# A change to a kernel

A Trainium2 kernel in raw Bass. Each change is traced through the code before it is run; then its result is given, and at the end why.

## The inputs

From the reference program:

~~~python
kernel_name = 'mk_decoder_postln_d1_seqx_r2_33f22c'
~~~

The reference program's inputs, by name, type and shape:

~~~text
x: float32 [8, 100, 512]
ctx_1024: float32 [8, 722, 512]
L0_attn_key: float32 [1024, 4, 512]
L0_attn_value: float32 [1024, 4, 512]
L0_attn_u_w: float32 [1024, 512]
L0_attn_u_b: float32 [1024]
L0_attn_v_w: float32 [1024, 512]
L0_attn_v_b: float32 [1024]
L0_attn_o_w: float32 [512, 1024]
L0_attn_o_b: float32 [512]
L0_attn_pos: float32 [8, 1023]
L0_attn_zero: float32 [8, 1]
L0_attn_neg: float32 [8, 1023]
L0_xattn_Wq: float32 [512, 512]
L0_xattn_bq: float32 [512]
L0_xattn_Wk: float32 [512, 512]
L0_xattn_bk: float32 [512]
L0_xattn_Wv: float32 [512, 512]
L0_xattn_bv: float32 [512]
L0_xattn_Wo: float32 [512, 512]
L0_xattn_bo: float32 [512]
L0_ffn_W1: float32 [8, 2048, 512]
L0_ffn_W2: float32 [8, 512, 2048]
L0_ffn_Wr: float32 [8, 512]
~~~

## The kernel

This version passes the check below. Parts that the changes do not touch are left out, as marked.

~~~python
import numpy as np
import concourse.bass as bass
from concourse import mybir
F32 = mybir.dt.float32
F32R = mybir.dt.float32r
I32 = mybir.dt.int32
ALU = mybir.AluOpType
ACT = mybir.ActivationFunctionType
AX = mybir.AxisListType.X
P = 128
N, L, D = 8, 100, 512
T = N * L
HT = T // 2
KD = D // P
TILES = -(-T // P)
FULL = T // P
LAST = T - FULL * P
F1 = 2 * D
MH = F1 // P
BS = P // N
AH, AD = 16, 32
HB = AH * L // 2
G4 = AH // 4
E, DFF = 8, 2048
CAP = 256
CT = CAP // P
PASSES = -(-T // CAP)
# ... lines 28 to 34 stand in the diff
ORDER = [(1, 0), (1, 1), (2, 0), (1, 2), (2, 1), (1, 3), (2, 2), (2, 3)]
PER = len(ORDER)
W1_PIECE = [ORDER.index((1, q)) for q in range(4)]
W2_PIECE = [ORDER.index((2, q)) for q in range(4)]
EXTRA = 2
def rows(t):
    return min(P, T - t * P)
def decoder_layer(nc, x_tok, x_feat, pieces, ffn_pieces, u_b, v_b, o_b, mix_taps, bq, bk, bv_bo,
                  router_w, out):
    routed = nc.dram_tensor("routed", (BLOCKS * CAP, D), F32, kind="Internal").ap()
    expert_out = nc.dram_tensor("expert_out", (BLOCKS * CAP, D), F32, kind="Internal").ap()
    top = [-(-nc.sbuf_base // 64) * 64]
    def sb(name, shape, dt=F32, offset=None):
        if offset is None:
            offset = top[0]
            top[0] += -(-int(np.prod(shape[1:])) * 4 // 32) * 32
        return nc.alloc_sbuf_tensor_at(name, list(shape), dt, offset=offset)
    FEAT = KD * T * 4
    raw = [sb(f"raw{i}", [P, 2048]) for i in range(RING)]
    whi = [sb(f"whi{i}", [P, 2048], F32R) for i in range(RING)]
    wlo = [sb(f"wlo{i}", [P, 2048], F32R) for i in range(RING)]
# ... lines 56 to 69 left out
    x2_feat = sb("x2_feat", [P, KD, T], F32, region_a)
# ... lines 71 to 93 left out
    x2_hi = sb("x2_hi", [P, TILES, D], F32R, region_a + FEAT)
    x2_lo = sb("x2_lo", [P, TILES, D], F32R, region_a + FEAT + TILES * D * 4)
# ... lines 96 to 107 left out
    ones = sb("ones", [P, P])
    before = sb("before", [P, P])
# ... lines 110 to 119 left out
    wr = sb("wr", [P, KD, E])
    lower = sb("lower", [P, E, E])
    first_row = sb("first_row", [P, E])
    valid = sb("valid", [P, TILES, 1])
# ... lines 124 to 133 left out
    row2 = sb("row2", [P, TILES], I32)
    gate1 = sb("gate1", [P, TILES])
    gate2 = sb("gate2", [P, TILES])
    assert top[0] <= nc.sbuf_usable_end, top[0]
    router_top = [region_c]
    def sb_router(name, shape, dt=F32):
        o = router_top[0]
        router_top[0] += -(-int(np.prod(shape[1:])) * 4 // 32) * 32
        assert router_top[0] <= region_c + 2 * FEAT
        return sb(name, shape, dt, o)
    S3 = [P, TILES, E]
    logits = sb_router("logits", S3)
    lg_exp = sb_router("lg_exp", S3)
    prob = sb_router("prob", S3)
    t_a = sb_router("t_a", S3)
    rank = sb_router("rank", S3)
    pick1 = sb_router("pick1", S3)
    pick2 = sb_router("pick2", S3)
    sel = sb_router("sel", [P, TILES + 1, E], F32R)
    place = sb_router("place", S3)
# ... lines 154 to 160 stand in the diff
    place0 = sb_router("place0", [P, TILES])
    bank = nc.alloc_psum_tensor("bank", [P, 8, 512], F32)
    def sem(name):
        return nc.alloc_semaphore(name)
    x_in, small_in, o_bias_in, bias2_in = sem("x_in"), sem("small_in"), sem("o_bias_in"), sem("bias2_in")
    xt_in = [sem(f"xt_in{c}") for c in range(3)]
    v0_in, v0_hi, v0_lo = sem("v0_in"), sem("v0_hi"), sem("v0_lo")
    consts = sem("consts")
    w_in = [sem(f"w_in{i}") for i in range(RING)]
    w_hi, w_lo = sem("w_hi"), sem("w_lo")
    sq_done, rms_done, diag_done = sem("sq_done"), sem("rms_done"), sem("diag_done")
    scale_mm, scale_row_done = sem("scale_mm"), sem("scale_row_done")
    xf_hi_done, xf_lo_done, mix_done = sem("xf_hi_done"), sem("xf_lo_done"), sem("mix_done")
    u_mm, u_scaled, u_act = sem("u_mm"), sem("u_scaled"), sem("u_act")
    v_mm, v_biased, v_act = sem("v_mm"), sem("v_biased"), sem("v_act")
    y_mm, y_gated, y_hi, y_lo = sem("y_mm"), sem("y_gated"), sem("y_hi"), sem("y_lo")
    half_bias, res1 = sem("half_bias"), sem("res1")
    o_mm, r1_done, var1, std1, x1_done = sem("o_mm"), sem("r1_done"), sem("var1"), sem("std1"), sem("x1_done")
    x1t_mm, x1t_hi, x1t_lo = sem("x1t_mm"), sem("x1t_hi"), sem("x1t_lo")
    kq_mm, kq_done = sem("kq_mm"), sem("kq_done")
    res2 = sem("res2")
    va_mm, va_done = sem("va_mm"), sem("va_done")
    s_mm, s_read, s_max, s_sub, s_exp, s_total = (sem(s) for s in
                                                ("s_mm", "s_read", "s_max", "s_sub", "s_exp", "s_total"))
    s_norm = [sem(f"s_norm{r}") for r in range(2)]
    pt_mm, pt_done, pv_mm = sem("pt_mm"), sem("pt_done"), sem("pv_mm")
    at_hi, at_lo = sem("at_hi"), sem("at_lo")
    o2_mm, r2_done, var2, std2, x2_done = sem("o2_mm"), sem("r2_done"), sem("var2"), sem("std2"), sem("x2_done")
    x2t_mm, x2t_done, lg_mm = sem("x2t_mm"), sem("x2t_done"), sem("lg_mm")
    lg_shift, lg_exped, sel_done, rank_mm = sem("lg_shift"), sem("lg_exped"), sem("sel_done"), sem("rank_mm")
    slot_done, x2_hi_done, x2_lo_done = sem("slot_done"), sem("x2_hi_done"), sem("x2_lo_done")
    rows_ready, blocks_ready = sem("rows_ready"), sem("blocks_ready")
    zero_set, zeroed, scattered = sem("zero_set"), sem("zeroed"), sem("scattered")
    block_begun = sem("block_begun")
    defined, all_out = sem("defined"), sem("all_out")
    xg_in = sem("xg_in")
    xgt_mm, xgt_hi, xgt_lo = sem("xgt_mm"), sem("xgt_hi"), sem("xgt_lo")
    g1_mm, h_act, h_split_hi, h_split = sem("g1_mm"), sem("h_act"), sem("h_split_hi"), sem("h_split")
    g2_mm, y_read, y_out = sem("g2_mm"), sem("y_read"), sem("y_out")
    pick_in = [[sem(f"pick_in{t}_{c}") for c in range(2)] for t in range(TILES)]
    norm2, norm3 = sem("norm2"), sem("norm3")
    var3, std3, out_ready, out_done = sem("var3"), sem("std3"), sem("out_ready"), sem("out_done")
    dve_step = sem("dve_step")
    V_ORDER = [0, 4, 5, 6, 1, 2, 3]
    X_PARTS = [(slice(0, 2), slice(0, HT)), (slice(2, KD), slice(0, HT)), (slice(0, KD), slice(HT, T))]
    def v_bank(g, t):
        return 4 + (TILES + t) % 4 if g else (4 + t) % 8
    def released(i):
        if i < FIRST:
            return {U0: (u_mm, 8), V0: (v_mm, TILES), U1: (u_mm, 16), V1: (v_mm, 2 * TILES),
                    O0: (o_mm, TILES), O1: (o_mm, TILES), WK: (kq_mm, 8), CTX0: (va_mm, N // 2),
                    CTX1: (va_mm, N), WQ: (kq_mm, 16), WV: (va_mm, N), WO: (o2_mm, TILES)}[i]
        return expert_piece_released(0, i - FIRST)
    def expert_piece_released(g, j):
        back = 1 if isinstance(j, int) and j < 0 else 0
        which, q = ORDER[j % PER]
        if which == 1:
            return g1_mm, (g - back) * 8 + 2 * q + 2
        return g2_mm, (g - back) * 4 + q + 1
    bc = lambda ap, shape: ap.broadcast_to(list(shape))
    def heads8(a, n, r):
        return a[:, n % 2, r * HB:(r + 1) * HB].rearrange("l (h s) -> l h s", s=L)
    with nc.Block() as block:
        @block.sync
        def _(sp):
            def load_piece(i):
                if i >= RING:
                    sp.wait_ge(w_lo, i - RING + 1)
# ... lines 229 to 238 left out
            sp.dma_start(x[:, 0:FULL, :], x_tok[0:FULL * P].rearrange("(t p) d -> p t d", p=P)).then_inc(x_in, 16)
            sp.dma_start(x[0:LAST, FULL, :], x_tok[FULL * P:T]).then_inc(x_in, 16)
# ... lines 241 to 246 left out
            sp.dma_start(wr[:], router_w).then_inc(small_in, 16)
# ... lines 248 to 252 left out
            for g in range(E):
                sp.dma_start(routed[g * CAP:(g + 1) * CAP].rearrange("(n p) d -> p n d", p=P),
                             bc(zeros[:].unsqueeze(1), [P, CT, D])).then_inc(zeroed, 16)
# ... lines 256 to 262 left out
            def load_expert_pieces(g):
                for j in range(EXTRA, PER + EXTRA):
# ... lines 265 to 268 left out
                    src = ffn_pieces[bass.ds((g & (E - 1)) * PER + j, 1)].rearrange("a p n -> (a p) n")
# ... lines 270 to 273 left out
                sp.dma_start(raw[i % RING][:], ffn_pieces[j]).then_inc(w_in[i % RING], 16)
            sp.wait_ge(blocks_ready, 1)
            blocks = sp.value_load(n_blocks[0:1, 0:1], min_val=E, max_val=BLOCKS)
            sp.wait_ge(zeroed, 16 * E)
            with sp.Fori(E - 1, blocks) as g:
                sp.dma_start(routed[bass.ds(g * CAP, CAP)].rearrange("(n p) d -> p n d", p=P),
                             bc(zeros[:].unsqueeze(1), [P, CT, D])).then_inc(zeroed, 16)
            for j in range(RING, PER + EXTRA):
                i = FIRST + j
                sp.wait_ge(w_lo, i - RING + 1)
                sp.dma_start(raw[i % RING][:], ffn_pieces[j]).then_inc(w_in[i % RING], 16)
            with sp.Fori(1, blocks) as g:
                load_expert_pieces(g)
            for t in range(TILES):
                sp.wait_ge(out_ready, t + 1)
                sp.dma_start(out[t * P:t * P + rows(t)], x[0:rows(t), t, :]).then_inc(out_done, 16)
            sp.wait_ge(out_done, 16 * TILES)
        @block.gpsimd
        def _(pool):
            pool.memset(ident[:], 0.0).then_inc(consts, 1)
# ... lines 294 to 300 stand in the diff
            pool.iota(first_row[:], [[CAP, E]], base=0, channel_multiplier=0,
                      allow_small_or_imprecise_dtypes=True).then_inc(consts, 1)
            pool.iota(slots[:], [[1, CAP]], base=1, channel_multiplier=0,
                      allow_small_or_imprecise_dtypes=True).then_inc(consts, 1)
            pool.wait_ge(consts, 10)
            pool.affine_select(out=ident[:], in_=ident[:], compare_op=ALU.not_equal, fill=1.0, base=0,
                               pattern=[[-1, P]], channel_multiplier=1).then_inc(consts, 1)
            pool.affine_select(out=before[:], in_=before[:], compare_op=ALU.is_gt, fill=0.0, base=0,
# ... lines 309 to 316 stand in the diff
            pool.wait_ge(o_bias_in, 16)
            pool.tensor_scalar(o_bias[:], o_bias[:], 0.5, None, ALU.mult).then_inc(half_bias, 1)
            pool.wait_ge(half_bias, 1)
            pool.wait_ge(sq_done, TILES)
            pool.wait_ge(mix_done, 1)
            for t in range(TILES):
                a = x[0:rows(t), t, :]
                pool.tensor_tensor(a, a, o_bias[0:rows(t)], ALU.add).then_inc(res1, 1)
            pool.wait_ge(bias2_in, 16)
            pool.wait_ge(x1t_mm, TILES)
            for r, ts in ((P, slice(0, FULL)), (LAST, slice(FULL, TILES))):
                a = x[0:r, ts, :]
                pool.tensor_tensor(a, a, bc(att_bias[0:r, 1:2, :], a.shape), ALU.add).then_inc(res2, 1)
            for n in range(N):
                for r in range(2):
                    pool.wait_ge(s_max, 2 * n + r + 1)
                    s = heads8(probs, n, r)
                    pool.tensor_tensor(s, s, bc(row_max[:, n % 2, 8 * r:8 * r + 8].unsqueeze(2), [L, 8, L]),
                                       ALU.subtract).then_inc(s_sub, 1)
                pool.wait_ge(s_total, n + 1)
                pool.tensor_tensor(s, s, bc(row_sum[:, n % 2, 8:16].unsqueeze(2), [L, 8, L]), ALU.mult)\
                    .then_inc(s_norm[1], 1)
            pool.wait_ge(w_lo, WO)
            for i in (WO, FIRST, FIRST + 1):
# ... lines 341 to 351 stand in the diff
            pool.wait_ge(zeroed, blocks * 16 + 16)
            pool.sem_inc(defined, 1)
            pool.wait_ge(defined, 1)
            for t in range(TILES):
                for to in (row1, row2):
                    pool.indirect_dma_start(
                        out=routed, out_offset=bass.IndirectOffsetOnAxis(ap=to[0:rows(t), t:t + 1], axis=0),
                        in_=x[0:rows(t), t, :], in_offset=None).then_inc(scattered, 16)
            pool.wait_ge(scattered, 32 * TILES)
            with pool.Fori(1, blocks) as g:
                pool.wait_ge(xgt_mm, g * 2)
                pool.dma_start(xg[:], routed[bass.ds(g * CAP, CAP)].rearrange("(s p) d -> p s d", p=P))\
                    .then_inc(xg_in, 16)
            pool.wait_ge(y_out, blocks * 16)
            pool.sem_inc(all_out, 1)
            pool.wait_ge(all_out, 1)
            def pick(written):
                for t in range(TILES):
                    for c, frm in enumerate((row1, row2)):
                        pool.indirect_dma_start(
                            out=picked[0:rows(t), t, c, :], out_offset=None, in_=written,
                            in_offset=bass.IndirectOffsetOnAxis(ap=frm[0:rows(t), t:t + 1], axis=0))\
                            .then_inc(pick_in[t][c], 16)
            with pool.If(blocks < E + 1):
                pick(expert_out[0:E * CAP])
# ... lines 377 to 379 left out
        def _(act):
# ... lines 381 to 389 left out
            def v_silu(g, t):
                act.wait_ge(v_biased, TILES * g + (V_ORDER.index(t) if g == 0 else t) + 1)
                act.activation(v_tok[0:rows(t), t, :], v_tok[0:rows(t), t, :], ACT.Silu).then_inc(v_act, 1)
# ... lines 393 to 408 left out
            act.wait_ge(consts, 15)
            act.wait_ge(x_in, 32)
            for t in range(TILES):
                r = rows(t)
# ... lines 413 to 445 left out
            act.wait_ge(consts, 15)
            for t in range(TILES):
                r = rows(t)
# ... lines 449 to 462 left out
            for i in range(8):
                kq(i)
                if i < TILES:
                    r = rows(i)
# ... lines 467 to 494 left out
            exp_of(1, 1)
            for n in range(N):
                turned(n, 1)
                attended_hi(n)
                if n + 1 < N:
                    turned(n + 1, 0)
                if n + 2 < N:
                    exp_of(n + 2, 0)
                    exp_of(n + 2, 1)
                if n == N // 2:
                    split_hi(WO)
            split_hi(FIRST)
            split_hi(FIRST + 1)
            def x2_out_of_psum(t):
                r = rows(t)
                act.wait_ge(x2t_mm, t + 1)
                act.activation(x2_feat[:, :, t * P:t * P + r],
                               bank[:, 4 + t % 2, :].rearrange("p (k c) -> p k c", k=KD)[:, :, 0:r],
                               ACT.Copy).then_inc(x2t_done, 1)
            def normalise(t, factors, done):
                r, b = rows(t), t % 2
# ... lines 516 to 523 stand in the diff
                act.wait_ge(var2, t + 1)
                act.activation(std[0:r, t % 2:t % 2 + 1], mv[0:r, t % 2, 1:2], ACT.Sqrt,
                               bias=eps_col[0:r, :]).then_inc(std2, 1)
# ... lines 527 to 536 stand in the diff
                i = FIRST + j
                act.wait_ge(w_in[i % RING], (g * 2 + (i // RING + 1)) * 16)
                if j >= RING or not isinstance(g, int):
                    act.wait_ge(*expert_piece_released(g, j - RING))
                else:
                    act.wait_ge(*released(i - RING))
                act.activation(whi[i % RING][:], raw[i % RING][:], ACT.Copy).then_inc(w_hi, 1)
            def expert(g):
                first = isinstance(g, int)
                for b in range(2):
                    act.wait_ge(xgt_mm, g * 2 + b + 1)
                    act.activation(xg_hi[:, 2 * b:2 * b + 2, :],
                                   bank[:, 6 + b, :].rearrange("p (k c) -> p k c", k=2), ACT.Copy)\
                       .then_inc(xgt_hi, 1)
                expert_hi(g, 2)
                if not first:
                    results(g)
                expert_hi(g, 3)
                for q, ahead in ((0, (4,)), (1, (5, 6)), (2, (7, 8)), (3, (9,))):
                    for b in range(2):
                        act.wait_ge(g1_mm, g * 8 + (2 * q + b + 1))
# ... lines 558 to 571 left out
            blocks = act.value_load(n_blocks[0:1, 0:1], min_val=E, max_val=BLOCKS)
# ... lines 573 to 576 left out
            for t in range(TILES):
                r = rows(t)
# ... lines 579 to 585 left out
        def _(dve):
            steps = [0]
            def link(ins):
                steps[0] += 1
                ins.then_inc(dve_step, 1)
                dve.wait_ge(dve_step, steps[0])
            def f(ap):
                return ap.bitcast(F32)
            def split_lo(i):
                dve.wait_ge(w_hi, i + 1)
                dve.tensor_tensor(wlo[i % RING][:], raw[i % RING][:], f(whi[i % RING][:]), ALU.subtract)\
                   .then_inc(w_lo, 1)
            def x_lo(c):
                ks, cols = X_PARTS[c]
                dve.wait_ge(xf_hi_done, c + 1)
                dve.tensor_tensor(xf_lo[:, ks, cols], x_f[:, ks, cols], f(xf_hi[:, ks, cols]), ALU.subtract)\
                   .then_inc(xf_lo_done, 1)
            def v_scale(g, t):
                r = rows(t)
# ... lines 605 to 607 left out
                dve.scalar_tensor_tensor(v_tok[0:r, t, :], bank[0:r, v_bank(g, t), :],
                                         scale_col[0:r, t:t + 1], v_bias[0:r, g * 512:(g + 1) * 512],
                                         ALU.mult, ALU.add).then_inc(v_biased, 1)
            def u_scale(g, n):
                j, hf = n // 2, n % 2
                cols = slice(hf * HT, (hf + 1) * HT)
# ... lines 614 to 616 left out
                dve.tensor_tensor(u_feat[:, j, cols], bank[:, n % 4, 0:HT], scale_row[:, cols], ALU.mult)\
                   .then_inc(u_scaled, 1)
            def gate(g, j):
# ... lines 620 to 623 left out
                for b_, c0 in ((a, 0), (a + 1, 512)):
                    u = u_feat[:, j, c0:min(c0 + 512, T)]
                    ins = dve.tensor_tensor(u, bank[:, b_, 0:u.shape[1]], u, ALU.mult)
                ins.then_inc(y_gated, 1)
                dve.wait_ge(y_hi, 4 * g + j + 1)
                dve.tensor_tensor(lo[:, j, :], u_feat[:, j, :], f(hi[:, j, :]), ALU.subtract).then_inc(y_lo, 1)
# ... lines 630 to 632 left out
            dve.tensor_tensor(wlo[0][:, 0:1024], raw[0][:, 0:1024], f(whi[0][:, 0:1024]), ALU.subtract)\
               .then_inc(v0_lo, 1)
            dve.wait_ge(w_hi, 1)
            dve.tensor_tensor(wlo[0][:, 1024:2048], raw[0][:, 1024:2048], f(whi[0][:, 1024:2048]), ALU.subtract)\
# ... lines 637 to 639 left out
            link(dve.tensor_scalar(scale_col[:], scale_col[:], 1e-8, None, ALU.add))
            link(dve.reciprocal(scale_col[:], scale_col[:]))
            dve.wait_ge(consts, 15)
            for t in range(TILES):
                r = rows(t)
                ins = dve.tensor_scalar(diag[:, t * P:t * P + r], ident[:, 0:r], scale_col[:, t:t + 1], None, ALU.mult)
# ... lines 646 to 654 left out
            dve.tensor_copy(ones_r[:], ones[:])
            dve.tensor_copy(before_r[:], before[:])
            link(dve.tensor_reduce(same_b[:], ident[:].rearrange("p (b i) -> p b i", i=N), AX, ALU.add))
            dve.tensor_tensor(mix[:].rearrange("p h (b i) -> p h b i", i=N),
                              bc(taps[:].rearrange("p (h i) -> p h i", i=N).unsqueeze(2), [P, MH, BS, N]),
                              bc(same_b[:].unsqueeze(1).unsqueeze(3), [P, MH, BS, N]), ALU.mult)\
# ... lines 661 to 678 left out
            def norm_stats(t, var):
                r, b = rows(t), t % 2
                link(dve.bn_stats(bn[0:r, b, :], x[0:r, t, :]))
                dve.bn_aggr(mv[0:r, b, :], bn[0:r, b, :]).then_inc(var, 1)
            def norm_apply(t, std_done, done):
                r, b = rows(t), t % 2
                dve.wait_ge(std_done, t + 1)
                link(dve.reciprocal(rstd[0:r, b:b + 1], std[0:r, b:b + 1]))
                dve.tensor_scalar(x[0:r, t, :], x[0:r, t, :], mv[0:r, b, 0:1], rstd[0:r, b:b + 1],
                                  ALU.subtract, ALU.mult).then_inc(done, 1)
            def norm_factors(t, std_done, applied, ready):
                r, b = rows(t), t % 2
# ... lines 691 to 693 left out
                link(dve.reciprocal(rstd[0:r, b:b + 1], std[0:r, b:b + 1]))
                dve.scalar_tensor_tensor(shift[0:r, b:b + 1], mv[0:r, b, 0:1], -1.0, rstd[0:r, b:b + 1],
                                         ALU.mult, ALU.mult).then_inc(ready, 1)
            dve.wait_ge(res1, TILES)
            for t in range(TILES):
                r = rows(t)
                dve.wait_ge(o_mm, t + 1)
                dve.scalar_tensor_tensor(x[0:r, t, :], x[0:r, t, :], 2.0, bank[0:r, t % 4, :], ALU.mult, ALU.add)\
# ... lines 702 to 708 left out
            for t in range(TILES):
                if t == 4:
                    split_lo(WQ)
                r = rows(t)
                dve.wait_ge(x1t_hi, t + 1)
                dve.tensor_tensor(x1_lo[:, :, t * P:t * P + r],
                                  bank[:, 4 + t % 2, :].rearrange("p (k c) -> p k c", k=KD)[:, :, 0:r],
                                  f(x1_hi[:, :, t * P:t * P + r]), ALU.subtract).then_inc(x1t_lo, 1)
            split_lo(WV)
            dve.wait_ge(bias2_in, 16)
            def values_biased(n):
# ... lines 720 to 722 left out
                dve.tensor_tensor(v_att[:, n % 2, :], bank[0:L, 6, :], att_bias[0:L, 0, :], ALU.add)\
                   .then_inc(va_done, 1)
            def scores_masked(n, r):
# ... lines 726 to 729 left out
                dve.tensor_tensor(s, bank[0:L, 2 * r:2 * r + 2, 0:G4 * L].rearrange("l j (g s) -> l j g s", g=G4),
                                  bc(causal[:].unsqueeze(1).unsqueeze(1), [L, 2, G4, L]), ALU.add)\
                   .then_inc(s_read, 1)
            def scores_max(n, r):
                dve.wait_ge(s_read, 2 * n + r + 1)
                dve.tensor_reduce(row_max[:, n % 2, 8 * r:8 * r + 8], heads8(probs, n, r), AX, ALU.max)\
                   .then_inc(s_max, 1)
            def normalised(n, r):
                total = row_sum[:, n % 2, 8 * r:8 * r + 8]
                dve.wait_ge(s_exp, 2 * n + r + 1)
                link(dve.tensor_reduce(total, heads8(probs, n, r), AX, ALU.add))
                if r:
                    dve.reciprocal(total, total).then_inc(s_total, 1)
                else:
                    link(dve.reciprocal(total, total))
                    dve.tensor_tensor(heads8(probs, n, r), heads8(probs, n, r), bc(total.unsqueeze(2), [L, 8, L]),
                                      ALU.mult).then_inc(s_norm[0], 1)
            def attended_lo(n):
                dve.wait_ge(at_hi, n + 1)
                mine = lambda a: a[:].rearrange("p k (l n) -> p k l n", n=N)[:, :, :, n]
                dve.tensor_tensor(mine(att_lo), bank[:, 7, 0:KD * L].rearrange("p (k c) -> p k c", k=KD),
                                  f(mine(att_hi)), ALU.subtract).then_inc(at_lo, 1)
            scores_masked(0, 0)
            scores_max(0, 0)
            scores_masked(0, 1)
            scores_max(0, 1)
            values_biased(0)
            scores_masked(1, 0)
            normalised(0, 0)
            normalised(0, 1)
            scores_masked(1, 1)
            scores_max(1, 0)
            scores_max(1, 1)
            values_biased(1)
            normalised(1, 0)
            normalised(1, 1)
            for n in range(N):
                if n + 2 < N:
                    scores_masked(n + 2, 0)
                    scores_max(n + 2, 0)
                    scores_masked(n + 2, 1)
                    scores_max(n + 2, 1)
                attended_lo(n)
                if n + 2 < N:
# ... lines 774 to 779 stand in the diff
                dve.wait_ge(o2_mm, t + 1)
                ins = dve.tensor_tensor(x[0:r, t, :], bank[0:r, t % 4, :], x[0:r, t, :], ALU.add)
                ins.then_inc(r2_done, 1)
                dve.wait_ge(r2_done, t + 1)
# ... lines 784 to 813 stand in the diff
                                          ALU.add, ALU.mult))
# ... lines 815 to 820 stand in the diff
               .then_inc(blocks_ready, 1)
            dve.tensor_scalar(over[:], places[:, 0:TILES, :], float(CAP), None, ALU.is_ge)
            link(dve.tensor_tensor(place[:], places[:, 0:TILES, :], bc(first_row[:].unsqueeze(1), S3), ALU.add))
            for c in range(2, PASSES):
                link(dve.scalar_tensor_tensor(over[:], places[:, 0:TILES, :], float(c * CAP), over[:],
                                              ALU.is_ge, ALU.add))
            link(dve.scalar_tensor_tensor(place[:], over[:], float((E - 1) * CAP), place[:], ALU.mult, ALU.add))
            dve.tensor_tensor(over[:], place[:], pick1[:], ALU.mult)
            link(dve.tensor_tensor(over2[:], place[:], pick2[:], ALU.mult))
            with nc.allow_low_precision("whole numbers"):
# ... lines 831 to 836 stand in the diff
            dve.tensor_tensor(over[:], pick1[:], prob[:], ALU.mult)
            link(dve.tensor_tensor(over2[:], pick2[:], prob[:], ALU.mult))
            dve.tensor_reduce(gate1[:], over[:], AX, ALU.add)
            link(dve.tensor_reduce(gate2[:], over2[:], AX, ALU.add))
            link(dve.tensor_tensor(r_col[:], gate1[:], gate2[:], ALU.add))
            link(dve.reciprocal(r_col2[:], r_col[:]))
            dve.tensor_tensor(gate1[:], gate1[:], r_col2[:], ALU.mult)
            link(dve.tensor_tensor(gate2[:], gate2[:], r_col2[:], ALU.mult))
            dve.wait_ge(w_lo, FIRST + 2)
            def expert_lo(g, j):
                i = FIRST + j
                dve.wait_ge(w_hi, g * PER + (i + 1))
                dve.tensor_tensor(wlo[i % RING][:], raw[i % RING][:], f(whi[i % RING][:]), ALU.subtract)\
                   .then_inc(w_lo, 1)
            def expert(g):
                first = isinstance(g, int)
                for b in range(2):
                    dve.wait_ge(xgt_hi, g * 2 + b + 1)
                    dve.tensor_tensor(xg_lo[:, 2 * b:2 * b + 2, :],
                                      bank[:, 6 + b, :].rearrange("p (k c) -> p k c", k=2),
                                      f(xg_hi[:, 2 * b:2 * b + 2, :]), ALU.subtract).then_inc(xgt_lo, 1)
                expert_lo(g, 2)
                expert_lo(g, 3)
                for q, ahead in ((0, (4,)), (1, (5, 6)), (2, (7, 8)), (3, (9,))):
# ... lines 861 to 866 left out
                    dve.tensor_tensor(h_lo[:, half, :, :], hidden[:, half, :, :], f(h_hi[:, half, :, :]),
                                      ALU.subtract).then_inc(h_split, 1)
# ... lines 869 to 871 left out
            blocks = dve.value_load(n_blocks[0:1, 0:1], min_val=E, max_val=BLOCKS)
# ... lines 873 to 878 left out
            def add_share(t, c, gate, after=None):
                r = rows(t)
# ... lines 881 to 883 left out
                return step(dve.scalar_tensor_tensor(x[0:r, t, :], picked[0:r, t, c, :], gate[0:r, t:t + 1],
                                                     x[0:r, t, :], ALU.mult, ALU.add))
            stats = None
            for t in range(TILES + 1):
                if t < TILES:
                    share = add_share(t, 0, gate1)
                if t:
                    q, rq = (t - 1) % 2, rows(t - 1)
# ... lines 892 to 900 left out
                if t < TILES:
                    dve.wait_ge(dve_step, share)
                    stats = step(dve.bn_stats(bn[0:rows(t), t % 2, :], x[0:rows(t), t, :]))
                if t:
                    dve.wait_ge(dve_step, inverse)
                    dve.scalar_tensor_tensor(shift[0:rq, q:q + 1], mv[0:rq, q, 0:1], -1.0, rstd[0:rq, q:q + 1],
                                             ALU.mult, ALU.mult).then_inc(norm3, 1)
        @block.tensor
        def _(pe):
# ... lines 910 to 917 left out
            def v_tile(g, t):
                r = rows(t)
# ... lines 920 to 936 left out
                mm.then_inc(u_mm, 1)
            def mix_head(g, j):
                idx = 4 * g + j
                if idx >= 2:
                    pe.wait_ge(y_gated, idx - 1)
                a = 6 if j % 2 == 0 else 4
                for t in range(TILES):
                    r = rows(t)
                    mm = pe.matmul(bank[:, a + t // 4, (t % 4) * P:(t % 4) * P + r],
                                   v_tok[0:r, t, j * P:(j + 1) * P], mix[0:r, 4 * g + j, 0:r],
                                   start=True, stop=True)
                mm.then_inc(y_mm, 1)
            gated = [(gated0_hi, gated0_lo), (gated1_hi, gated1_lo)]
            def project(t, half):
                r = rows(t)
                if half == 0 and t >= 4:
                    pe.wait_ge(r1_done, t - 3)
                w = wh(O1 if half else O0)
                for k in range(KD):
                    mm = mm3(bank[0:r, t % 4, :], [a[:, k, t * P:t * P + r] for a in gated[half]],
# ... lines 957 to 965 stand in the diff
                ks = range(2 * kh, 2 * kh + 2)
                pe.wait_ge(xf_hi_done, kh + 1)
                pe.wait_ge(hi_ready, 1)
                for t in range(EARLY):
                    for k in ks:
                        pe.matmul(bank[:, 4 + t, :], xf_hi[:, k, t * P:(t + 1) * P], w_hi0[:, k, :],
                                  start=(k == 0), stop=False)
                pe.wait_ge(xf_lo_done, kh + 1)
                for t in range(EARLY):
                    for k in ks:
                        pe.matmul(bank[:, 4 + t, :], xf_lo[:, k, t * P:(t + 1) * P], w_hi0[:, k, :],
                                  start=False, stop=False)
            pe.wait_ge(v0_lo, 1)
            pe.wait_ge(w_lo, V0 + 1)
            for t in range(EARLY):
                for k in range(KD):
                    mm = pe.matmul(bank[:, 4 + t, :], xf_hi[:, k, t * P:(t + 1) * P], w_lo0[:, k, :],
                                   start=False, stop=(k == KD - 1))
                mm.then_inc(v_mm, 1)
            pe.wait_ge(xf_lo_done, 3)
# ... lines 986 to 989 left out
            for hf in range(2):
                mm = pe.matmul(bank[:, 3 + hf, 0:HT], ones[:], diag[:, hf * HT:(hf + 1) * HT], start=True, stop=True)
# ... lines 992 to 1043 left out
            def x1_transpose(t):
                r = rows(t)
# ... lines 1046 to 1074 left out
            def scores(n):
                cols = slice(n * L, (n + 1) * L)
                for r in range(2):
                    if n >= 1:
                        pe.wait_ge(s_read, 2 * n + r - 1)
                    for g in range(G4):
                        for j in range(2 * r, 2 * r + 2):
                            part = slice(AD * j, AD * (j + 1))
# ... lines 1083 to 1112 left out
            scores(1)
            values(1)
            for n in range(N):
                probs_turned(n, 0)
                if 0 < n < N - 1:
                    values(n + 1)
                probs_turned(n, 1)
                if n + 2 < N:
                    scores(n + 2)
                weighted(n)
            def x2_transpose(t):
                r = rows(t)
                pe.wait_ge(x2_done, t + 1)
                if t >= 2:
                    pe.wait_ge(x2t_done, t - 1)
                for k in range(KD):
                    mm = pe.transpose(bank[:, 4 + t % 2, k * P:k * P + r], x[0:r, t, k * P:(k + 1) * P],
                                      ident[0:r, 0:r])
                mm.then_inc(x2t_mm, 1)
            def route(t):
                r = rows(t)
                pe.wait_ge(x2t_done, t + 1)
                for k in range(KD):
                    mm = pe.matmul(bank[0:r, 7, t * E:(t + 1) * E], x2_feat[:, k, t * P:t * P + r], wr[:, k, :],
                                   start=(k == 0), stop=(k == KD - 1))
                mm.then_inc(lg_mm, 1)
            pe.wait_ge(at_lo, N)
            pe.wait_ge(w_lo, WO + 1)
            pe.wait_ge(s_read, 2 * N)
            pe.wait_ge(pt_done, 2 * N)
            for t in range(TILES):
                r = rows(t)
                if t >= 4:
                    pe.wait_ge(r2_done, t - 3)
                for k in range(KD):
                    mm = mm3(bank[0:r, t % 4, :], [a[:, k, t * P:t * P + r] for a in (att_hi, att_lo)],
                             [a[:, k, :] for a in wh(WO)], k == 0, k == KD - 1)
                mm.then_inc(o2_mm, 1)
                if t >= 3:
                    x2_transpose(t - 3)
                if t >= 4:
                    route(t - 4)
# ... lines 1155 to 1168 stand in the diff
                w = wh(i)
                for ft in range(4):
                    b = ft // 2
                    if b * 2 == ft and (q >= 2 or not isinstance(g, int)):
                        pe.wait_ge(h_act, g * 8 + (2 * q + b - 3))
                    for k in range(KD):
                        if (q, ft, k) == (0, 0, 2):
                            pe.wait_ge(xgt_lo, g * 2 + 2)
                        mm = mm3(bank[:, 2 * (q % 2) + b, (ft % 2) * CAP:(ft % 2 + 1) * CAP],
                                 [a[:, k, ft * P:(ft + 1) * P] for a in w],
                                 [a[:, k, :] for a in (xg_hi, xg_lo)], k == 0, k == KD - 1)
                    if ft % 2:
                        mm.then_inc(g1_mm, 1)
            def through_w2(g, q, back=0):
                i = FIRST + W2_PIECE[q] - PER * back
                pe.wait_ge(w_lo, g * PER + (i + 1))
                pe.wait_ge(h_split, g * 4 + (q + 1 - 4 * back))
                if q == 0 and isinstance(g, int):
                    pe.wait_ge(rows_ready, 1)
                elif q == 0:
# ... lines 1189 to 1195 left out
            def select_block0():
                pe.wait_ge(x2_lo_done, TILES)
                for b in range(2):
                    for k in range(2 * b, 2 * b + 2):
                        for t in range(TILES):
                            if k == 0:
                                pe.wait_ge(slot_done, t + 1)
                            for i, a in enumerate((x2_hi, x2_lo)):
                                mm = pe.matmul(bank[:, 6 + b, (k % 2) * CAP:(k % 2 + 1) * CAP],
                                               a[0:rows(t), t, k * P:(k + 1) * P], slot0[0:rows(t), t, :],
# ... lines 1206 to 1229 left out
            blocks = pe.value_load(n_blocks[0:1, 0:1], min_val=E, max_val=BLOCKS)
# ... lines 1231 to 1233 left out
def kernel(x, ctx_1024, L0_attn_key, L0_attn_value, L0_attn_u_w, L0_attn_u_b, L0_attn_v_w, L0_attn_v_b,
# ... lines 1235 to 1253 left out
    w1 = np.asarray(L0_ffn_W1).reshape(E, 4, 512, KD, P).transpose(0, 1, 4, 3, 2).reshape(E, 4, P, 2048)
    w2 = np.asarray(L0_ffn_W2).reshape(E, D, 4, 4, P).transpose(0, 2, 4, 3, 1).reshape(E, 4, P, 2048)
    ffn = np.stack([(w1 if which == 1 else w2)[:, q] for which, q in ORDER], 1).reshape(E * PER, P, 2048)
# ... lines 1257 to 1260 left out
    def col(b):
        return np.asarray(b).reshape(-1, P).T
    arrays = {
        "x_tok": xt, "x_feat": by_k(xt), "pieces": pieces, "ffn_pieces": ffn,
        "u_b": col(L0_attn_u_b), "v_b": np.asarray(L0_attn_v_b), "o_b": np.asarray(L0_attn_o_b),
        "mix_taps": taps, "bq": col(L0_xattn_bq), "bk": col(L0_xattn_bk),
# ... lines 1267 to 1276 left out
~~~

## The check

Each version is built for the chip and then run in the instruction-level simulator with its race detector on. The run must end, and the outputs must be finite and agree with the reference within bounds. A version can fail by a data race, a semaphore race, a deadlock, NaN or inf, wrong values, a read of memory that it has not written, or a refusal by the build. The simulator fills memory that was never written with NaN and refuses most reads of bytes that still belong to an earlier tile. The race detector takes semaphore waits and drains, with what follows from them, as order. Queue order serves between TensorE's matmuls and transposes, except in the row-tile case below; on another engine it does not order a compute instruction's write after an earlier compute instruction's read, whatever the distance. It also counts as data races, when nothing orders them, two engines on one PSUM bank and 32-partition quadrant, reads included; two matmuls from different row tiles of one tiling mode into one bank and quadrant; and two Pool instructions in which different Q7 cores both read or both write the same 16 partitions, the cores being counted from each operand's start partition. A wait on an engine's compute instruction covers its earlier compute instructions. Most reads of SBUF or PSUM bytes last written under another tensor's name are refused, padding included.

## Change 1, to the kernel above

~~~diff
--- before.py
+++ after.py
@@ -28,7 +28,12 @@
 BLOCKS = PASSES * E
 RING = 4
 EPS = 1e-5
+TIE = 1e-37
+FIRST_RANKED = TILES - 2
 WARM = 5
+WARM_LAST = 6
+WARM_RANK = 9
+WARM_SLOT = 7
 MASKED = -1e30
 V0, U0, U1, V1, O0, O1, WK, CTX0, CTX1, WQ, WV, WO = range(12)
 FIRST = 12
@@ -154,7 +159,6 @@
     over = sb_router("over", S3)
     over2 = sb_router("over2", S3)
     gt = sb_router("gt", [P, TILES, E * E])
-    eq = sb_router("eq", [P, TILES, E * E])
     r_col = sb_router("r_col", [P, TILES])
     r_col2 = sb_router("r_col2", [P, TILES])
     m_col = sb_router("m_col", [P, 4])
@@ -294,7 +298,7 @@
             pool.memset(ones[:], 1.0).then_inc(consts, 1)
             pool.memset(before[:], 1.0).then_inc(consts, 1)
             pool.memset(causal[:], 0.0).then_inc(consts, 1)
-            pool.memset(lower[:], 1.0).then_inc(consts, 1)
+            pool.memset(lower[:], 0.0).then_inc(consts, 1)
             pool.memset(valid[:], 1.0).then_inc(consts, 1)
             pool.memset(eps_col[:], EPS).then_inc(consts, 1)
             pool.memset(scale_col[:], 0.0).then_inc(consts, 1)
@@ -309,8 +313,8 @@
                                pattern=[[1, P]], channel_multiplier=-1).then_inc(consts, 1)
             pool.affine_select(out=causal[:], in_=causal[:], compare_op=ALU.is_ge, fill=MASKED, base=0,
                                pattern=[[-1, L]], channel_multiplier=1).then_inc(consts, 1)
-            pool.affine_select(out=lower[:], in_=lower[:], compare_op=ALU.is_gt, fill=0.0, base=0,
-                               pattern=[[1, E], [-1, E]], channel_multiplier=0).then_inc(consts, 1)
+            pool.affine_select(out=lower[:], in_=lower[:], compare_op=ALU.is_ge, fill=-TIE, base=0,
+                               pattern=[[-1, E], [1, E]], channel_multiplier=0).then_inc(consts, 1)
             pool.affine_select(out=valid[:, :, 0], in_=valid[:, :, 0], compare_op=ALU.is_ge, fill=0.0,
                                base=T - 1, pattern=[[-P, TILES]], channel_multiplier=-1).then_inc(consts, 1)
             pool.memset(zeros[:], 0.0).then_inc(zero_set, 1)
@@ -341,11 +345,6 @@
                 pool.wait_ge(w_hi, i + 1)
                 pool.tensor_tensor(wlo[i % RING][:], raw[i % RING][:], whi[i % RING][:].bitcast(F32), ALU.subtract)\
                     .then_inc(w_lo, 1)
-            for t in range(TILES):
-                r = rows(t)
-                pool.wait_ge(x2_hi_done, t + 1)
-                pool.tensor_tensor(x2_lo[0:r, t, :], x[0:r, t, :], x2_hi[0:r, t, :].bitcast(F32), ALU.subtract)\
-                    .then_inc(x2_lo_done, 1)
             pool.wait_ge(blocks_ready, 1)
             blocks = pool.value_load(n_blocks[0:1, 0:1], min_val=E, max_val=BLOCKS)
             pool.wait_ge(rows_ready, 1)
@@ -516,8 +515,7 @@
                 act.wait_ge(factors, t + 1)
                 act.activation(x[0:r, t, :], x[0:r, t, :], ACT.Identity, bias=shift[0:r, b:b + 1],
                                scale=rstd[0:r, b:b + 1]).then_inc(done, 1)
-            def x2_halves(t):
-                x2_out_of_psum(t)
+            def x2_high(t):
                 act.activation(x2_hi[0:rows(t), t, :], x[0:rows(t), t, :], ACT.Copy).then_inc(x2_hi_done, 1)
             for t in range(TILES):
                 r = rows(t)
@@ -527,10 +525,13 @@
                 if t:
                     normalise(t - 1, norm2, x2_done)
                 if t >= 2:
-                    x2_halves(t - 2)
+                    x2_out_of_psum(t - 2)
+                    x2_high(t - 2)
+            x2_out_of_psum(TILES - 2)
             normalise(TILES - 1, norm2, x2_done)
-            x2_halves(TILES - 2)
-            x2_halves(TILES - 1)
+            x2_high(TILES - 2)
+            x2_out_of_psum(TILES - 1)
+            x2_high(TILES - 1)
             act.wait_ge(lg_shift, 1)
             act.activation(lg_exp[:], t_a[:], ACT.Exp).then_inc(lg_exped, 1)
             def expert_hi(g, j):
@@ -774,6 +775,11 @@
                     normalised(n + 2, 0)
                     values_biased(n + 2)
                     normalised(n + 2, 1)
+            def x2_low(t):
+                r = rows(t)
+                dve.wait_ge(x2_hi_done, t + 1)
+                dve.tensor_tensor(x2_lo[0:r, t, :], x[0:r, t, :], f(x2_hi[0:r, t, :]), ALU.subtract)\
+                   .then_inc(x2_lo_done, 1)
             dve.wait_ge(res2, 2)
             for t in range(TILES):
                 r = rows(t)
@@ -784,30 +790,39 @@
                 norm_stats(t, var2)
                 if t:
                     norm_factors(t - 1, std2, x2_done, norm2)
+                if t >= 3:
+                    x2_low(t - 3)
             norm_factors(TILES - 1, std2, x2_done, norm2)
             link(dve.memset(logits[:], 0.0))
             dve.tensor_copy(sel[:, TILES, :], zeros[:, 0:E])
-            dve.wait_ge(lg_mm, TILES)
             lg = bank[:, 7, 0:TILES * E].rearrange("p (t e) -> p t e", e=E)
-            dve.tensor_copy(logits[:, 0:FULL, :], lg[:, 0:FULL, :])
-            link(dve.tensor_copy(logits[0:LAST, FULL:, :], lg[0:LAST, FULL:, :]))
             col = lambda a, s=S3: bc(a[:].unsqueeze(2), s)
-            link(dve.tensor_reduce(r_col[:], logits[:], AX, ALU.max))
-            dve.tensor_tensor(t_a[:], logits[:], col(r_col), ALU.subtract).then_inc(lg_shift, 1)
-            dve.wait_ge(lg_exped, 1)
-            mine = bc(lg_exp[:].unsqueeze(3), [P, TILES, E, E])
-            other = bc(lg_exp[:].unsqueeze(2), [P, TILES, E, E])
-            gt4, eq4 = (a[:].rearrange("p t (e o) -> p t e o", e=E) for a in (gt, eq))
-            link(dve.tensor_tensor(eq4, other, mine, ALU.is_equal))
-            dve.tensor_tensor(gt4, other, mine, ALU.is_gt)
-            link(dve.tensor_tensor(eq[:], eq[:], bc(lower[:].rearrange("p e o -> p (e o)").unsqueeze(1),
-                                                    [P, TILES, E * E]), ALU.mult))
-            link(dve.tensor_tensor(gt[:], gt[:], eq[:], ALU.add))
-            link(dve.tensor_reduce(rank[:], gt4, AX, ALU.add))
-            dve.scalar_tensor_tensor(sel[:, 0:TILES, :], rank[:], 1.5, bc(valid[:], S3), ALU.is_lt, ALU.mult)\
-               .then_inc(sel_done, 1)
+            def ranked(t0, t1):
+                n = t1 - t0
+                dve.wait_ge(lg_mm, t1)
+                full = min(t1, FULL)
+                done = dve.tensor_copy(logits[:, t0:full, :], lg[:, t0:full, :])
+                if t1 > FULL:
+                    done = dve.tensor_copy(logits[0:LAST, FULL:, :], lg[0:LAST, FULL:, :])
+                link(done)
+                ts = slice(t0, t1)
+                mine = bc(logits[:, ts, :].unsqueeze(3), [P, n, E, E])
+                other = bc(logits[:, ts, :].unsqueeze(2), [P, n, E, E])
+                g4 = gt[:, ts, :].rearrange("p t (e o) -> p t e o", e=E)
+                link(dve.tensor_tensor(g4, other, mine, ALU.subtract))
+                link(dve.tensor_tensor(gt[:, ts, :], gt[:, ts, :],
+                                       bc(lower[:].rearrange("p e o -> p (e o)").unsqueeze(1), [P, n, E * E]),
+                                       ALU.is_gt))
+                link(dve.tensor_reduce(rank[:, ts, :], g4, AX, ALU.add))
+                dve.scalar_tensor_tensor(sel[:, ts, :], rank[:, ts, :], 1.5, bc(valid[:, ts, :], [P, n, E]),
+                                         ALU.is_lt, ALU.mult).then_inc(sel_done, 1)
+            ranked(0, FIRST_RANKED)
+            x2_low(TILES - 3)
+            ranked(FIRST_RANKED, TILES)
             dve.tensor_scalar(pick1[:], rank[:], 0.0, None, ALU.is_equal)
             link(dve.tensor_scalar(pick2[:], rank[:], 1.0, None, ALU.is_equal))
+            x2_low(TILES - 2)
+            x2_low(TILES - 1)
             dve.wait_ge(rank_mm, 1)
             places = bank[:, 5, 0:(TILES + 1) * E].rearrange("p (t e) -> p t e", e=E)
             link(dve.scalar_tensor_tensor(place0[:], places[:, 0:TILES, 0], 1.0, f(sel[:, 0:TILES, 0]),
@@ -815,6 +830,8 @@
             for t in range(TILES):
                 dve.tensor_scalar(slot0[:, t, :], slots[:], place0[:, t:t + 1], None, ALU.is_equal)\
                    .then_inc(slot_done, 1)
+            link(dve.tensor_reduce(r_col[:], logits[:], AX, ALU.max))
+            dve.tensor_tensor(t_a[:], logits[:], col(r_col), ALU.subtract).then_inc(lg_shift, 1)
             link(dve.tensor_reduce(m_col[:, 0:1], places[:, TILES, :], AX, ALU.max))
             link(dve.tensor_scalar(m_col[:, 1:2], m_col[:, 0:1], float(CAP), None, ALU.is_gt))
             dve.tensor_scalar(n_blocks[:], m_col[:, 1:2], float(BLOCKS - E), float(E), ALU.mult, ALU.add)\
@@ -831,6 +848,7 @@
                 dve.tensor_reduce(row1[:], over[:], AX, ALU.add)
                 dve.tensor_reduce(row2[:], over2[:], AX, ALU.add).then_inc(rows_ready, 1)
             dve.wait_ge(rows_ready, 1)
+            dve.wait_ge(lg_exped, 1)
             link(dve.tensor_reduce(r_col[:], lg_exp[:], AX, ALU.add))
             link(dve.reciprocal(r_col2[:], r_col[:]))
             link(dve.tensor_tensor(prob[:], lg_exp[:], col(r_col2), ALU.mult))
@@ -957,9 +975,11 @@
                              [a[:, k, :] for a in w], half == 0 and k == 0, half == 1 and k == KD - 1)
                 if half:
                     mm.then_inc(o_mm, 1)
+            def keep_warm(n):
+                for _ in range(n):
+                    pe.matmul(bank[:, 3, 0:P], ones[:], ones[:], start=True, stop=True)
             pe.wait_ge(consts, 10)
-            for _ in range(WARM):
-                pe.matmul(bank[:, 3, 0:P], ones[:], ones[:], start=True, stop=True)
+            keep_warm(WARM)
             w_hi0, w_lo0 = wh(V0)
             EARLY = HT // P
             for kh, hi_ready in ((0, v0_hi), (1, w_hi)):
@@ -1155,14 +1175,20 @@
             for t in range(TILES - 3, TILES):
                 x2_transpose(t)
                 route(t - 1)
+                if t == TILES - 2:
+                    pe.wait_ge(r2_done, 4)
+                    keep_warm(WARM_LAST)
             route(TILES - 1)
-            pe.wait_ge(sel_done, 1)
+            pe.wait_ge(r2_done, TILES)
+            keep_warm(WARM_RANK)
+            pe.wait_ge(sel_done, 2)
             mm = pe.matmul(bank[:, 5, 0:(TILES + 1) * E], before_r[:], sel[:].rearrange("p t e -> p (t e)"),
                            start=True, stop=False)
             for t in range(TILES):
                 mm = pe.matmul(bank[:, 5, (t + 1) * E:(TILES + 1) * E], ones_r[:],
                                bc(sel[:, t:t + 1, :], [P, TILES - t, E]), start=False, stop=(t == TILES - 1))
             mm.then_inc(rank_mm, 1)
+            keep_warm(WARM_SLOT)
             def through_w1(g, q):
                 i = FIRST + W1_PIECE[q]
                 pe.wait_ge(w_lo, g * PER + (i + 1))
~~~

### Trace

1. The hunks in order; T=800, TILES=7, FULL=6, LAST=32.
- Constants: TIE=1e-37, FIRST_RANKED=5, three warm-up counts.
- `eq` is removed; `r_col`, `r_col2`, `m_col` and `place0` slide down by 7*64*4=1792 bytes.
- `lower` is memset to 0; its `affine_select` now fills -TIE, `consts` count unchanged.
- Pool's `x2_lo` loop and its `x2_hi_done` waits are removed.
- ACT: `x2_halves` is split into `x2_out_of_psum` and `x2_high`, with a new tail order.
- DVE: `x2_low(t)` is added, writing `x2_lo` and incrementing `x2_lo_done`.
- DVE: ranking runs on logits in two parts, `ranked(0, 5)` and `ranked(5, 7)`, reading bank 7; `sel_done` rises twice.
- DVE: `r_col` and `t_a` (`lg_shift`) move after the slots; the `lg_exped` wait moves after `rows_ready`.
- PE: `keep_warm` writes bank 3 at four places; the wait becomes `sel_done` 2.

2. Is the new `lower` right? The value -e+o is kept as 0 when o>=e and filled with -1e-37 when o<e. `gt` becomes (other - mine) > lower. For o<e an equal pair gives 0 > -1e-37, true; for o>=e only a positive difference counts. That is the old tie rule, lower index first, and 1e-37 is a normal fp32 number. Two logits whose exponentials had rounded equal now rank by logit, which matters only on near ties. The 14 `consts` users keep their counts, since one memset and one select each still increment once.

3. Does the moved router memory get read before it is written? `r_col` is written by `tensor_reduce(r_col[:], logits...)` before `t_a`; `place0` and `m_col` by linked instructions before their readers. `gt` is written by the subtraction first, and `logits` by the linked memset. All bytes are written under the new names, and the total shrinks.

4. Pool lost its waits on `x2_hi_done`. Its scatter reads `x`, written last by ACT's `normalise`. Pool waits `blocks_ready`, which DVE increments after `x2_low(TILES - 1)` and therefore after `dve.wait_ge(x2_hi_done, 7)`; ACT's `x2_high(6)` follows every `normalise`. The order survives through DVE.

5. Does `x2_low` deadlock the DVE loop? At DVE t=3, `x2_low(0)` needs `x2_hi_done` 1. ACT's t=2 pass needs `var2` 3 and `norm2` 2 (both from DVE t=2) and `x2t_mm` 1. PE gives that after o2 tile 3, which has no `r2_done` wait. At t=5, `x2_low(2)` needs ACT t=4: `var2` 5, `norm2` 4 (DVE t=4, placed before `x2_low(1)`), and `x2t_mm` 3 from PE t=5, which waits `r2_done` 2. At t=6, `x2_low(3)` needs ACT t=5: `var2` 6, `norm2` 5, `x2t_mm` 4 from PE t=6 with `r2_done` 3. Every value is already available.

6. The ACT tail: `x2_out_of_psum(5)` needs `x2t_mm` 6. PE's tail t=5 transposes tile 5 after `x2_done` 6, from `normalise(5)` in ACT's t=6 pass, and `x2t_done` 4. Then `normalise(6)` needs `norm2` 7 from DVE's `norm_factors(6)`. PE t=6 needs `x2_done` 7 and then `route(5)` needs `x2t_done` 6, both met. `x2_high(5)` reads `x` that ACT itself wrote, but the `x2t_mm` 6 wait before it passes only after `x2_done` 6. Likewise `x2t_mm` 7 precedes `x2_high(6)`. No cycle.

7. Is `keep_warm` safe on bank 3? It writes all four quadrants. Bank 3's o2 tile is t=3 only, and DVE's read of it gives `r2_done` 4; the tail waits exactly `pe.wait_ge(r2_done, 4)`. Later calls follow `r2_done` 7. `through_w1` reuses bank 3 on PE after, with start flags per group in `mm3`, and TensorE order carries these writes. Closed.

8. Bank 7 now. Before the change the DVE reads of `lg` came after `dve.wait_ge(lg_mm, TILES)`, when PE had finished all routes. Now `ranked(0, 5)` does `dve.wait_ge(lg_mm, 5)` and then `dve.tensor_copy(logits[:, 0:5, :], lg[:, 0:5, :])`, reading bank 7 on all 128 partitions, columns 0:40.

9. Can PE be writing bank 7 at that time? `lg_mm` reaches 5 with `route(4)`, at tail t=5. Then come `keep_warm(6)`, `x2_transpose(6)`, `route(5)` into `bank[0:128, 7, 40:48]`, and `route(6)` into `bank[0:32, 7, 48:56]`. The question is whether any wait puts the copy before `route(5)`. PE waits `r2_done` 4 (early in DVE's loop), `x2_done` 7, `x2t_done` 5 and 6. `x2_done` 7 leads back to `norm2` 7, DVE's `norm_factors(6)`, which precedes the copy in DVE's program. `x2t_done` 6 comes from ACT, which waits only on `x2t_mm`. Nothing on PE waits for anything DVE does after `norm_factors(6)`.

10. In the other direction, DVE's copy waits only for `lg_mm` 5, so it does not follow `route(5)`. The two are unordered. The columns are disjoint, but the Trainium skill's PSUM page says two engines on one bank and 32-partition quadrant collide even at disjoint columns, and that guarding must be by bank and quadrant. `route(5)` touches all four quadrants, as does the copy; `route(6)` also overlaps in quadrant 0. The check counts this as a data race. The six warm matmuls merely delay PE, and order nothing.

11. The second part: `ranked(5, 7)` waits `lg_mm` 7, after which PE leaves bank 7 alone; copies cover tile 5 with 128 rows and tile 6 with 32. Each `sel` part increments `sel_done`, and PE waits for 2, so the rank matmul sees both. `sel[:, TILES, :]` is set earlier, covered by links.

12. The `lg_exped` move: ACT waits `lg_shift`, which DVE gives after `slot_done`; DVE waits `lg_exped` after `rows_ready`. ACT's blocking wait holds no work that rank or slots need. The later rewrite of `r_col` follows `lg_exped`, hence the `t_a` subtraction that read it. Sound.

13. Weighing: values, waits and memory hold elsewhere. The one fault is the DVE copy out of bank 7 against `route(5)` and `route(6)` writes, unordered on every schedule as the detector sees it. The forecast is a reported PSUM data race, with the run otherwise able to end.

Verdict before the run: it fails with a data race (chance of passing: 4 in 100).

### Result

The version failed with a data race.

~~~text
PsumBankConflict: PSUM bank conflict (core 0): PE WRITE(bank) and the earlier DVE READ(bank) both use PSUM bank 7, partitions 0-31, and nothing orders them: the earlier instruction is DVE instruction #254 and engine PE is only synchronized with DVE instructions through #251.
Prior Instruction I-1716 : DVE TensorCopy wait:S[lg_mm]>=5 out=[dt.float32@logits_130_set:[[56, 128], [1, 40]]] in=[dt.float32@bank_set+3584:[[4096, 128], [1, 40]]]  update:S[dve_step]++1
Current Instruction I-3666 :  PE Matmult wait:S[x2t_done]>=6 out=[dt.float32@bank_set+3624:[[4096, 128], [1, 8]]] in=[dt.float32@wr_113_set:[[32, 128], [1, 8]], dt.float32@x2_feat_72_set+640:[[3200, 128], [1, 128]]] start_tensor_calc=True stop_tensor_calc=False tile_size=(128, 128) tile_position=(0, 0) 
~~~

## Trying a fix

Steps 8 to 10 found this. DVE #254, the I-1716 copy of `[1, 40]` after `lg_mm` 5, is the earlier read. I-3666 is `route(5)`: offset 3624 is bank 7, column 40. PE's knowledge of DVE stops at #251. A second bank separates them without making PE wait for the ranking.

~~~diff
--- before.py
+++ after.py
@@ -796,9 +796,9 @@
             link(dve.memset(logits[:], 0.0))
             dve.tensor_copy(sel[:, TILES, :], zeros[:, 0:E])
-            lg = bank[:, 7, 0:TILES * E].rearrange("p (t e) -> p t e", e=E)
             col = lambda a, s=S3: bc(a[:].unsqueeze(2), s)
             def ranked(t0, t1):
                 n = t1 - t0
                 dve.wait_ge(lg_mm, t1)
+                lg = bank[:, 7 if t0 < FIRST_RANKED else 6, 0:TILES * E].rearrange("p (t e) -> p t e", e=E)
                 full = min(t1, FULL)
                 done = dve.tensor_copy(logits[:, t0:full, :], lg[:, t0:full, :])
@@ -1154,5 +1154,6 @@
                 pe.wait_ge(x2t_done, t + 1)
                 for k in range(KD):
-                    mm = pe.matmul(bank[0:r, 7, t * E:(t + 1) * E], x2_feat[:, k, t * P:t * P + r], wr[:, k, :],
+                    mm = pe.matmul(bank[0:r, 7 if t < FIRST_RANKED else 6, t * E:(t + 1) * E],
+                                   x2_feat[:, k, t * P:t * P + r], wr[:, k, :],
                                    start=(k == 0), stop=(k == KD - 1))
                 mm.then_inc(lg_mm, 1)
~~~

Tiles 0 to 4 stay in bank 7 and tiles 5 and 6 go to bank 6, which `ranked(5, 7)` reads after `lg_mm` 7. The last values in bank 6 were read before `at_lo` reached N, which PE awaits. `select_block0` reuses both banks after `x2_lo_done` 7, behind both copies. Columns and counts stay. The remaining risk is a left-out use of bank 6 or a fault in the moved `x2_lo` work that the first report hid. Chance of passing: 88 in 100.

The patched version passed the check.

The pass confirms that moving tiles 5 and 6 to bank 6 removes the conflict and that no second failure lay behind it in this check. The patched version was not run on a chip. The patch cures the fault and adds no wait. It keeps the early ranking's freedom to overlap the later routes, and costs only the use of bank 6 for two tiles. The printed code shows no other place to mend.

## Why change 1 failed

The deciding rule is in the check and on the Trainium skill's PSUM page: two engines may not use one bank and 32-partition quadrant at once, reads and disjoint columns included. Before the change, `dve.wait_ge(lg_mm, TILES)` put all routes ahead of any read of `lg`.

A chip would be exposed too: overlapping accesses raise `PSUM_COLLISION` and colliding reads mostly return wrong data. Whether these two overlap in time was not run.

The trace in hindsight. Steps 8 to 10 decided it.

False words:
- Step 2, "The 14 `consts` users": `consts` is waited on up to 15, and no printed count is 14.
- Step 9, "Nothing on PE waits for anything DVE does after `norm_factors(6)`": `pe.wait_ge(sel_done, 2)` does, though only after `route(6)`.
- Step 11, "after which PE leaves bank 7 alone": `select_block0` writes `bank[:, 6 + b, ...]`, so bank 7 at b=1. Its `pe.wait_ge(x2_lo_done, TILES)` follows both logits copies, because `x2_low(TILES - 1)` comes later on DVE.

The patched version keeps the bank 3 warm-ups, Pool's lost waits and the `x2_low` order, so the check objects to none of them.

To carry over. When a reader's wait on a bank is lowered from the last producer to an earlier one, look for another engine's accesses to the same bank and quadrants, reads included, that nothing now orders before or after the read, even at disjoint columns.
